# A change to a kernel

A Trainium2 kernel in raw Bass. Each change is traced through the code before it is run; then its result is given, and at the end why.

## The inputs

The reference program's inputs, by name, type and shape:

~~~text
x: float32 [3125, 128]
src: int32 [100000]
dst: int32 [100000]
edge_attr_64: float32 [100000, 64]
edge_type_16: int32 [100000]
L0_gnn_We1: float32 [320, 32]
L0_gnn_be1: float32 [32]
L0_gnn_We2: float32 [32, 128]
L0_gnn_be2: float32 [128]
L0_gnn_Wn1: float32 [256, 64]
L0_gnn_bn1: float32 [64]
L0_gnn_Wn2: float32 [64, 128]
L0_gnn_bn2: float32 [128]
L1_gnn_W: float32 [128, 128]
L1_gnn_a_src: float32 [4, 32]
L1_gnn_a_tgt: float32 [4, 32]
L2_gnn_W: float32 [128, 128]
L2_gnn_a_left: float32 [16, 8]
L2_gnn_a_right: float32 [16, 8]
L2_gnn_bias: float32 [128]
L3_gnn_bases: float32 [8, 128, 128]
L3_gnn_coefficients: float32 [16, 8]
L3_gnn_w_self: float32 [128, 128]
~~~

## The kernel

This version passes the check below. Parts that the changes do not touch are left out, as marked.

~~~python
import math
from contextlib import ExitStack
from itertools import chain
import concourse.bass as bass
from concourse import mybir
ALU = mybir.AluOpType
ACT = mybir.ActivationFunctionType
AX = mybir.AxisListType
F32 = mybir.dt.float32
I32 = mybir.dt.int32
BF16 = mybir.dt.bfloat16
SP, DVE, ACTE, PEE = mybir.EngineType.SP, mybir.EngineType.DVE, mybir.EngineType.Activation, mybir.EngineType.PE
F16 = mybir.dt.float16
P = 128
N_NODES = 3125
N_BINS = -(-N_NODES // P)
N_ROWS = N_BINS * P
FULL = N_NODES // P
LAST = N_NODES - FULL * P
D = 128
# ... lines 21 to 23 left out
TILES = 4
BLOCK = TILES * P
HALF_TILES = TILES // 2
HALF = HALF_TILES * P
UNROLL = 16
GROUP = 8
WIDE = 2 * GROUP
N_FULL = -(-N_EDGES // HALF)
N_MAIN = -(-N_EDGES // BLOCK)
N_EXTRA = N_BINS - 1
N_BLOCKS = N_MAIN + N_EXTRA // 2
N_HALVES = 2 * N_BLOCKS
EXTRA = 2 * N_MAIN
# ... lines 37 to 39 left out
N_REL, N_BASES = 16, 8
HID1, HID2 = 32, 64
IN_D = EDGE_D + HID1
EPS = 1e-5
BIG = 1e30
DW = 4
WORDS = 1024
N_TILES = N_BLOCKS * TILES
KEY_BIT, INDEX_BIT = 18, 2
# ... lines 49 to 52 left out
MIXED = IN_TURN = list(range(N_BLOCKS))
def real_halves(o):
    return [h for h in range(2) if o >= N_MAIN or 2 * o + h < N_FULL]
def real_tiles(o):
    return [t for t in range(TILES) if t // HALF_TILES in real_halves(o) and (o < N_MAIN or t % HALF_TILES == 0)]
def half_width(o):
    return P if o >= N_MAIN else HALF
# ... lines 60 to 67 stand in the diff
        for lag, fn in stages:
            if 0 <= k - lag < N_BLOCKS:
                fn(k - lag, (k - lag) // UNROLL, (k - lag) % UNROLL)
        if k >= first:
            next(extra, None)
    for _ in extra:
        pass
def pipeline(eng, stages, unroll=UNROLL):
    deepest = max(lag for lag, _ in stages)
    for step in range(N_BLOCKS + deepest):
        for lag, fn in stages:
            k = step - lag
            if 0 <= k < N_BLOCKS:
                fn(k, k // unroll, k % unroll)
class Shared:
    pass
class Chain:
    def __init__(self, eng, sem):
        self.eng, self.sem, self.n = eng, sem, 0
    def do(self, ins):
        self.n += 1
        ins.then_inc(self.sem, 1)
        self.eng.wait_ge(self.sem, self.n)
class Core:
# ... lines 92 to 100 left out
    def sb(self, name, shape, dt=F32):
        return self.ctx.enter_context(self.nc.sbuf_tensor(f"{self.tag}_{name}", shape, dt))
    def ps(self, name, shape=(P, 512)):
        return self.ctx.enter_context(self.nc.psum_tensor(f"{self.tag}_ps_{name}", list(shape), F32))
    def sem(self, name):
        self.taken.append(self.nc.alloc_semaphore(name=f"{self.tag}_s_{name}"))
        return self.taken[-1]
    def sems(self, name, n):
        return [self.sem(f"{name}{i}") for i in range(n)]
    def block(self):
        return self.ctx.enter_context(self.nc.Block())
def constants(nc, g):
    with Core(nc, "con") as c:
        s_c = c.sem("c")
# ... lines 115 to 163 left out
def block_tables(v, ch, g, sort, turn, bins_i, bins_f, starts):
# ... lines 165 to 173 left out
    yield v.sem_inc(s_row, 1)
# ... lines 175 to 196 left out
def source_words(v, g, s_ord, s_res, s_src):
# ... lines 198 to 207 left out
        ins = v.tensor_single_scalar(p_i[:, bit:bit + 1], p_i[:, 0:1], bit, ALU.logical_shift_right)
# ... lines 209 to 221 left out
    for _ in range(SRC_AT - 4):
        yield
    v.wait_ge(s_src, 48)
    src_i, dst_i, type_i, mixed = g.source
# ... lines 226 to 261 left out
def relation_weights(v, g, s_in, s_wall):
    v.wait_ge(s_in, 32)
    per_base = g.coef[:].rearrange("p (r b) -> p r b", b=N_BASES)
    wide, n = [D, 4, D], 0
# ... lines 266 to 278 left out
def sort_rows(v, ch, here, there, width):
    size = 2
    while size <= width:
# ... lines 282 to 286 left out
        here, there = there, here
        step = half // 2
        while step:
# ... lines 290 to 292 left out
            here, there = there, here
# ... lines 294 to 307 left out
def ordered_rows(v, g, s_ord, n):
    here, there = g.words_in[:].bitcast(F32), g.words[:].bitcast(F32)
    size = 2
    while size <= WORDS:
        step = size // 2
        while step:
# ... lines 314 to 316 left out
            here, there, step = there, here, step // 2
# ... lines 318 to 324 left out
    here, there = g.words[:].bitcast(F32), g.words_in[:].bitcast(F32)
    scratch = g.H[:].rearrange("p a f -> p (a f)")
    other, turned = scratch[:, 0:WORDS], scratch[:, WORDS:2 * WORDS]
# ... lines 328 to 348 left out
        here, there = there, here
# ... lines 350 to 357 left out
    here, there = g.words, g.words_in
# ... lines 359 to 375 left out
SORT_K = N_MAIN // 2
# ... lines 377 to 387 left out
        ins = v.scalar_tensor_tensor(sort.pick[:, a % PICKS, :], sort.rank[:], sort.base[0:SORT_P, a:a + 1],
                                     sort.in_bin[0], ALU.add, ALU.mult)
# ... lines 390 to 403 left out
    parts = [(g.rec_d[:, 2 * first:2 * n, :].rearrange("p (k t) w -> p k (t w)", t=HALF_TILES),
              dram[first * HALF:n * HALF, :].rearrange("(k p t) w -> p k (t w)", p=P, t=HALF_TILES))]
# ... lines 406 to 425 left out
        spare = c.sb("spare", [SORT_K, 12 * BLOCK + 1], I32)[:]
        mixed, tidy = (spare[:, n * BLOCK * DW:(n + 1) * BLOCK * DW].rearrange("p (e w) -> p e w", w=DW) for n in range(2))
# ... lines 428 to 439 left out
        ht, stage = c.sb("ht", [D, N_ROWS]), c.sb("stage", [P, N_BINS, HID1])
# ... lines 441 to 681 left out
THREE = [range(a, min(a + 3, N_BINS)) for a in range(0, N_BINS, 3)]
def span(bins):
    return slice(bins[0], bins[-1] + 1)
class Norm:
# ... lines 686 to 689 left out
        self.s_own, self.s_fin, self.s_var, self.s_std, self.s_rstd, self.s_h, self.s_shares = (
            c.sem(n) for n in "own fin var std rstd h shares".split())
    def begin(self, v):
        g = self.g
        self.ch = Chain(v, self.s_own)
# ... lines 695 to 704 left out
        g, ch, here = self.g, self.ch, span(THREE[n])
# ... lines 706 to 722 left out
    def add_shares(self, gp):
        for n, bins in enumerate(THREE):
            there = self.g.X[:, span(bins), :]
# ... lines 726 to 736 left out
        here = span(THREE[n])
        act.activation(self.g.std[:, here], self.mv[:, here, 1], ACT.Sqrt, bias=self.eps[:]).then_inc(self.s_std, 1)
    def scales(self, v, n):
        here = span(THREE[n])
# ... lines 741 to 758 left out
        mm = pe.transpose(p_t[n % len(p_t)][:, i * P:(i + 1) * P], g.H[:, a, :], g.ident[:])
# ... lines 760 to 764 left out
def attention_nodes(nc, g, layer, tables):
    heads = 4 if layer == 1 else 8
    f, wide = D // heads, D + 2 * heads
    with Core(nc, f"n{layer}") as c:
        norm = Norm(nc, c, g, layer)
        ht, w = c.sb("ht", [D, N_ROWS]), c.sb("w", [D, wide])
        prod = c.sb("prod", [D, 2, heads, f])
        whole = c.sb("stage", [P, N_BINS, tables.shape[-1]])
        stage = whole[:, :, 0:heads * (f + 1)].rearrange("p a (h f) -> p a h f", h=heads)
        p_t, p_m, p_w = [c.ps(f"t{i}") for i in range(2)], [c.ps(f"m{i}") for i in range(2)], c.ps("w")
        s_t, s_tc, s_w, s_wc, s_m, s_mc, s_row, s_one, s_prod = (
            c.sem(n) for n in "t tc w wc m mc row one prod".split())
        block = c.block()
        @block.vector
        def _(v):
# ... lines 780 to 783 left out
            rows = g.a1 if layer == 1 else g.a2
            order = "p s (h f) -> p s h f" if layer == 1 else "p s (f h) -> p s h f"
# ... lines 786 to 790 left out
            v.tensor_reduce(w[:, D:wide].rearrange("p (s h) -> p s h", s=2), prod[:], AX.X, ALU.add).then_inc(s_wc, 1)
# ... lines 792 to 799 left out
        def _(act):
            for n in range(len(THREE) + 3):
# ... lines 802 to 807 left out
                if 0 <= n - 3:
                    m, here = n - 3, span(THREE[n - 3])
                    act.wait_ge(s_m, m + 1)
                    made = p_m[m % 2][:, 0:len(THREE[m]) * wide].rearrange("p (a w) -> p a w", w=wide)
# ... lines 812 to 814 left out
                    act.copy(g.tgt[:, here, 0:heads], made[:, :, D + heads:wide]).then_inc(s_mc, 1)
        @block.tensor
        def _(pe):
            if layer == 2:
                pe.transpose(p_w[:, 0:D], g.w2[:], g.ident[:]).then_inc(s_w, 1)
# ... lines 820 to 834 left out
        def _(gp):
            if layer == 1:
                gp.memset(stage[:, :, :, f], 1.0).then_inc(s_one, 1)
            norm.clear(gp)
        @block.sync
        def _(sp):
            if layer == 1:
                sp.wait_ge(s_one, 1)
            rows = tables.rearrange("(a n) f -> n a f", a=N_BINS)
            for n in range(2, len(THREE), 3):
                here = slice(THREE[n - 2][0], THREE[n][-1] + 1)
                sp.wait_ge(s_mc, n + 1)
                sp.dma_start(rows[:, here, :], whole[:, here, :]).then_inc(s_row, 16)
# ... lines 848 to 850 left out
def ge(eng, sem, value):
    if isinstance(value, int) and value <= 0:
        return
    eng.wait_ge(sem, value)
AT_ONCE = 4
def halves_of(nc, engine, table, order, most):
    held = {}
    def read(halves):
        return nc.values_load_multi_w_load_instructions(
            table[0:1, halves], [engine], min_val=0, max_val=most,
            skip_runtime_bounds_check_because="the table is clipped to this range where it is made")[1]
    def two(k):
        o = order[k]
# ... lines 864 to 871 stand in the diff
    def two(o):
        e = 2 * (o - N_MAIN)
        return enumerate(nc.values_load_multi_w_load_instructions(
            table[0:1, e:e + 2], [engine], min_val=0, max_val=N_EDGES - P,
            skip_runtime_bounds_check_because="the table is clipped to this range where it is made")[1])
    return two
def tick(eng, sem):
    eng.sem_inc(sem, 1)
def gather_stage(gp, offsets, row, table, s_free, s_g, order, ready=None):
    def gather(k, q, b):
        ge(gp, s_free, k - (UNROLL - 1))
        if ready:
            ready(k)
        for t in real_tiles(order[k]):
            gp.indirect_dma_start(row[b][:, t, :], None, table,
                                  bass.IndirectOffsetOnAxis(offsets(order[k], t), axis=0)).then_inc(s_g[b], 16)
    return gather
def source_of(g, word=0):
    return lambda o, t: g.rec_d[:, o * TILES + t, word:word + 1]
def last_halves(v, ch, g, c):
    ends, odd = g.ends, g.odd[:]
    own, more, at = c.sb("own", [P, N_BINS]), c.sb("more", [P, N_EXTRA]), c.sb("at", [P, N_EXTRA])
# ... lines 894 to 902 left out
def edge_mlp(nc, g, args, edge_attr, edges_dram, rec_d_dram):
    with Core(nc, "mlp") as c:
        hot = [c.sb(f"hot{b}", [P, TILES, P]) for b in range(RING)]
        row = [c.sb(f"row{b}", [P, TILES, IN_D]) for b in range(UNROLL)]
# ... lines 907 to 918 left out
        s_g, s_tick = c.sems("g", UNROLL), c.sem("tick")
        (s_init, s_hot, s_turn, s_turned, s_dst, s_h1, s_h1r, s_em, s_emr, s_h2, s_h2r, s_nm, s_nmr,
         s_sum, s_acc) = (c.sem(n) for n in
                          "init hot turn turned dst h1 h1r em emr h2 h2r nm nmr sum acc".split())
        s_e, s_r, s_aim = c.sems("e", UNROLL), c.sems("r", LAPS), c.sems("aim", UNROLL)
        s_x = c.sems("x", N_BLOCKS - N_MAIN)
        s_loc, s_hot_t, s_q, s_neg, s_ord, s_res, s_src = (
            c.sem(n) for n in "loc hot_t q neg ord res src".split())
# ... lines 927 to 941 left out
        def _(gp):
            gp.sem_inc(s_init, 1)
# ... lines 944 to 956 left out
        def _(sp):
            unsorted = sp.value_load(g.unsorted[0:1, 0:1], min_val=0, max_val=1)
            starts = starts_of(nc, SP, g.start)
            def load_records(k, dram):
# ... lines 961 to 965 left out
                if 2 <= k < 2 + N_BLOCKS - N_MAIN:
                    extra = N_MAIN + k - 2
                    for h, start in starts(extra):
                        at = (2 * extra + h) * HALF_TILES
# ... lines 970 to 972 left out
            def load_run(k, q, b):
# ... lines 974 to 982 left out
                else:
                    for h in real_halves(o):
                        at, tiles = (2 * o + h) * HALF, slice(h * HALF_TILES, (h + 1) * HALF_TILES)
# ... lines 986 to 1012 left out
        def _(act):
            def turned(k, q, b):
                act.wait_ge(s_turn, k + 1)
                ge(act, s_h1, k - 1)
                wide = half_width(MIXED[k])
                act.copy(by_half(row_t[b % 2])[:, :, 0:wide], by_half(p_row)[0:IN_D, :, 0:wide]).then_inc(s_turned, 1)
            def h1_relu(k, q, b):
                act.wait_ge(s_h1, k + 1)
                ge(act, s_em, k - 1)
                wide = half_width(MIXED[k])
                act.activation(h1[b % 2][:, 0:wide], p_h1[0:2 * HID1, 0:wide], ACT.Relu).then_inc(s_h1r, 1)
            def em_relu(k, q, b):
                act.wait_ge(s_em, k + 1)
                ge(act, s_h2, k - 1)
                wide = half_width(MIXED[k])
                act.activation(by_half(em[b % 2])[:, :, 0:wide], p_em[:, :, 0:wide], ACT.Relu,
                               bias=g.be2[:]).then_inc(s_emr, 1)
            def h2_relu(k, q, b):
                act.wait_ge(s_h2, k + 1)
                ge(act, s_nm, k - 1)
                wide = half_width(MIXED[k])
# ... lines 1034 to 1036 left out
        def _(pe):
# ... lines 1038 to 1046 left out
            def sides(k):
                wide = half_width(MIXED[k])
                return [(n, slice(n * HALF, n * HALF + wide), p_h2[n * HID2:(n + 1) * HID2, 0:wide]) for n in range(2)]
            def firsts(k):
                wide = half_width(MIXED[k])
# ... lines 1052 to 1087 left out
            def mm_nm(k, q, b):
# ... lines 1089 to 1091 left out
                for t in range(2):
                    for n in range(2):
                        if n * HALF_TILES + t not in real_tiles(MIXED[k]):
                            continue
                        rows = slice(n * HID2, (n + 1) * HID2)
# ... lines 1097 to 1099 left out
            def mm_sum(k, q, b):
# ... lines 1101 to 1107 left out
                mm.then_inc(s_sum, 1)
            pipeline(pe, [(1, turn), (3, mm_h2), (2, mm_h1), (4, mm_sum), (2, mm_em), (3, mm_nm), (2, mm_q)])
        @block.vector
        def _(v):
# ... lines 1112 to 1115 left out
            v.sem_inc(s_init, 1)
            last_halves(v, ch, g, c)
            v.wait_ge(s_init, 2)
            def localize(k, q, b):
                o = MIXED[k]
                records(v)(k)
                target = g.rec_d[:, o * TILES:(o + 1) * TILES, 1].bitcast(F32).rearrange("p (h t) -> p h t", h=2)
                shift = g.shift[:, 2 * o:2 * o + 2].unsqueeze(2).broadcast_to([P, 2, HALF_TILES])
                v.tensor_tensor(target, target, shift, ALU.add).then_inc(s_loc, 1)
# ... lines 1125 to 1156 left out
RING = 4
# ... lines 1158 to 1166 left out
def bring_aims(sp, dst, starts, aim, o, s_aim):
    if o >= N_MAIN:
        for h, start in starts(o):
            sp.dma_start(aim[:, h * HALF:h * HALF + P], dst[bass.ds(start, P)].partition_broadcast(P)).then_inc(s_aim, 16)
    else:
        n = min(BLOCK, N_EDGES - o * BLOCK)
        sp.dma_start(aim[:, 0:n], dst[o * BLOCK:o * BLOCK + n].partition_broadcast(P)).then_inc(s_aim, 32)
def add_sum(nc, v, g, bin_of, p_sum, width, ring, s_sum, s_acc, s_tick):
    bins = halves_of(nc, DVE, bin_of, MIXED, N_BINS - 1)
    def fn(k, q, b):
        bank = p_sum if ring == 1 else p_sum[b % ring]
        tick(v, s_tick)
        both = bins(k)
        v.wait_ge(s_sum, k + 1)
        for h, a in both:
            ge(v, s_acc, 2 * k + h)
            there = g.acc[:, bass.ds(a, 1), 0:width]
            v.tensor_tensor(there, there, half_sum(bank, h, width).unsqueeze(1), ALU.add).then_inc(s_acc, 3 - len(both) if h == 0 else 1)
    return fn
WORD_RUNS = [(n, min(n + 32, EXTRA)) for n in range(0, EXTRA, 32)]
DECODED_FIRST, DECODE_EVERY = 3, 12
def word_run(g, n):
# ... lines 1189 to 1219 stand in the diff
        for b in range(N_BASES):
            ch.do(v.tensor_tensor(prod, one, per_base[:, b].unsqueeze(1).broadcast_to(wide), ALU.mult))
            ch.do(v.tensor_reduce(g.mixes[:, here, b], prod, AX.X, ALU.add))
def relation(nc, g, args, tables, out):
    with Core(nc, "rel") as c:
        norm = Norm(nc, c, g, 3)
        ht = g.rec_d[:].rearrange("p a w -> p (a w)").bitcast(F32)[:, 0:N_ROWS]
        ring, banks = 3, 4
        stage = c.sb("stage", [P, ring, N_REL * D])
        sort = Shared()
        sort.blocks_i = c.sb("blocks_i", [P, N_BINS], I32)
        sort.blocks, sort.upto, sort.step = (c.sb(n, [P, N_BINS]) for n in ("blocks", "upto", "step"))
        sort.past, sort.cols = c.sb("past", [N_BINS, EXTRA]), c.sb("cols", [N_BINS, 1])
        sort.odd, sort.start_f = c.sb("odd", [P, N_EXTRA]), c.sb("start_f", [P, N_EXTRA])
# ... lines 1234 to 1246 stand in the diff
                 for o in range(EARLY)]
        fours = [range(a, min(a + 4, N_BINS)) for a in range(0, N_BINS, 4)]
        p_acc, p_x = c.ps("acc", (P, len(fours) * 4 * D)), c.ps("x")
        bank = [p_acc[:, n * 512:(n + 1) * 512] for n in range(len(fours))]
        p_m, p_t, sort.p_total, sort.p_pos = bank[0:banks], bank[4:5], bank[5], bank[6]
# ... lines 1252 to 1258 stand in the diff
        runs = list(range(len(WORD_RUNS)))
        order = runs[:5] + [len(runs)] + runs[5:]
        def decoded(o):
            return order.index(len(runs) if o >= N_MAIN else 2 * o // 32) + 1
        @block.sync
        def _(sp):
            def words(n):
                sp.dma_start(*word_run(g, n)).then_inc(s_word[n], 16)
            words(0)
            by_node = g.tabh.rearrange("(a n) f -> n a f", a=N_BINS)
            by_bin = tables.rearrange("(a n r) f -> a n (r f)", a=N_BINS, n=P)
            for a in range(N_BINS):
                if a in (1, 2, 4):
                    n = (1, 2, 4).index(a)
                    here = slice(THREE[3 * n][0], THREE[3 * n + 2][-1] + 1)
                    sp.wait_ge(norm.s_h, 3 * n + 3)
                    sp.dma_start(by_node[:, here, :], g.H[:, here, :]).then_inc(s_row, 16)
                ge(sp, s_mc, copies(True, a, 3))
                sp.wait_ge(s_ma, copies(False, a, 3))
                sp.dma_start(by_bin[a], stage[:, a % ring, :]).then_inc(s_out[a % ring], 16)
                if a in (20, 22):
# ... lines 1280 to 1287 stand in the diff
                if bins[0] < last:
                    sp.dma_start(out[bins[0] * P:last * P, :].rearrange("(a b) f -> b a f", b=P),
                                 g.X[:, bins[0]:last, :]).then_inc(s_o, 16)
            sp.dma_start(out[FULL * P:N_NODES, :], g.X[0:LAST, FULL, :]).then_inc(s_o, 16)
            sp.wait_ge(s_o, 16 * len(fours))
            sp.wait_ge(s_row, 48)
        @block.gpsimd
        def _(gp):
            norm.add_shares(gp)
            gp.wait_ge(s_node_i, 1)
            gp.wait_ge(s_row, 48)
# ... lines 1299 to 1304 stand in the diff
                                          bass.IndirectOffsetOnAxis(node_i[:, at:at + 1], axis=0)).then_inc(s_early, 16)
# ... lines 1306 to 1319 stand in the diff
                if n < len(THREE):
                    norm.deviation(act, n)
                if 0 < n <= len(THREE):
                    norm.apply(act, n - 1)
            for n in range(5):
                scaled(n)
                if n == 1:
                    keep_three(act, ht, p_t, 0, s_t, s_tc)
            for a in range(N_BINS):
                if a >= ring:
                    act.wait_ge(s_out[a % ring], 16 * (a // ring))
                for part in range(4):
                    if not by_vector(a, part):
                        act.wait_ge(s_m, banks * a + part + 1)
                        act.copy(stage[:, a % ring, part * 512:(part + 1) * 512], p_m[part]).then_inc(s_ma, 1)
                scaled(2 * a + 5)
                scaled(2 * a + 6)
                if a % 3 == 1 and a // 3 + 1 < len(THREE):
# ... lines 1338 to 1340 left out
            for o in range(N_MAIN, N_BLOCKS):
                for h, start in starts(o):
                    at = (2 * o + h) * HALF_TILES
                    act.dma_start(g.word[:, at:at + 1], g.words_dram[bass.ds(start, P)].rearrange("(p t) -> p t", t=1)
                                  ).then_inc(s_word[-1], 16)
            def measure_gap(k):
                o = ORDER[k]
                ge(act, s_sum, k - (HOTS - 1))
                act.wait_ge(s_loc, decoded(o))
                for t in real_tiles(o):
                    at = o * TILES + t
                    ins = act.activation(hot[k % HOTS][:, t, :], g.iota[:], ACT.Square, scale=-1.0, bias=local[:, at:at + 1])
                ins.then_inc(s_gap, 1)
            def make_hot(k):
                act.wait_ge(s_gap, k + 1)
                there = hot[k % HOTS][:, tile_slice(ORDER[k]), :]
                act.activation(there, there, ACT.Relu, scale=-1.0, bias=1.0).then_inc(s_hot, 1)
# ... lines 1358 to 1363 left out
        def _(pe):
            pe.transpose(p_m[3][:, 0:D], g.w_self[:], g.ident[:]).then_inc(s_w, 1)
# ... lines 1366 to 1368 left out
            def product(a, part):
                if a:
                    vector = by_vector(a - 1, part)
                    pe.wait_ge(s_mc if vector else s_ma, copies(vector, a - 1, part))
                pe.matmul(p_m[part], ht[:, a * P:(a + 1) * P],
                          g.wall[:, 4 * part:4 * part + 4, :].rearrange("i r o -> i (r o)"),
                          start=True, stop=True).then_inc(s_m, 1)
            for a in range(N_BINS):
                pe.wait_ge(s_tc, a // 3 + 1)
                for part in range(4):
                    product(a, part)
                if a % 3 == 1 and a // 3 + 1 < len(THREE):
                    turn_three(pe, g, norm, p_t, a // 3 + 1, s_tc, s_t)
                if a == TURNS_AT:
                    table_turns(pe, g, sort, turn)
                if a == SUMS_AT:
                    table_sums(pe, g, sort, turn)
            pe.wait_ge(s_mc, copies(True, N_BINS - 1, 3))
            pe.wait_ge(s_ma, copies(False, N_BINS - 1, 3))
            pe.wait_ge(s_tabs, 1)
# ... lines 1389 to 1433 stand in the diff
            v.wait_ge(s_w, 1)
            v.tensor_copy(g.w_self[:], p_m[3][:, 0:D]).then_inc(s_wc, 1)
            norm.begin(v)
            norm.residual(v, 0)
            for n in range(len(THREE)):
                if n + 1 < len(THREE):
                    norm.residual(v, n + 1)
                v.wait_ge(norm.s_fin, n + 1)
                norm.scan(v, n)
# ... lines 1443 to 1448 stand in the diff
            later = source_tables(v, ch, g, sort, turn, bins_f, s_cnt)
            for a in range(N_BINS):
                first = True
                for part in range(4):
                    if by_vector(a, part):
                        v.wait_ge(s_m, banks * a + part + 1)
                        if first and a >= ring:
                            v.wait_ge(s_out[a % ring], 16 * (a // ring))
                        first = False
# ... lines 1458 to 1463 stand in the diff
            def decode(i):
                n = order[i]
                if n == len(runs):
                    v.wait_ge(s_word[-1], 16 * N_EXTRA)
                    halves, tiles = slice(EXTRA, N_HALVES), slice(HALF_TILES * EXTRA, HALF_TILES * N_HALVES, HALF_TILES)
                    each = 1
                else:
                    v.wait_ge(s_word[n], 16)
                    halves, each = slice(*WORD_RUNS[n]), HALF_TILES
                    tiles = slice(HALF_TILES * halves.start, HALF_TILES * halves.stop)
                v.tensor_scalar(g.index[:, tiles], g.word[:, tiles], INDEX_BIT, 0xFFFF, ALU.logical_shift_right,
                                ALU.bitwise_and).then_inc(s_ix, 1)
                v.tensor_single_scalar(number[:, tiles], g.word[:, tiles], KEY_BIT, ALU.logical_shift_right).then_inc(s_node, 1)
                v.wait_ge(s_node, i + 1)
                wide = [P, halves.stop - halves.start, each]
                v.tensor_tensor(local[:, tiles].rearrange("p (h t) -> p h t", t=each),
                                number[:, tiles].rearrange("p (h t) -> p h t", t=each),
# ... lines 1481 to 1515 stand in the diff
                v.tensor_tensor(g.X[:, here, :], g.X[:, here, :], p_acc[:, bins[0] * D:(bins[-1] + 1) * D].rearrange(
                    "p (a f) -> p a f", f=D), ALU.add).then_inc(s_sums, 1)
def three_parts(v, ch, parts, rest, x):
    ch.do(v.tensor_copy(parts[:, :, 0, :], x))
    ch.do(v.tensor_tensor(rest, x, parts[:, :, 0, :], ALU.subtract))
    ch.do(v.tensor_copy(parts[:, :, 1, :], rest))
    ch.do(v.tensor_tensor(rest, rest, parts[:, :, 1, :], ALU.subtract))
    ch.do(v.tensor_copy(parts[:, :, 2, :], rest))
def softmax_sum(nc, g, args):
    H, f = 4, D // 4
    W = H * (f + 1)
    ROW = W + H
    LANES = GROUP * H
    cells = [P, GROUP, TILES, H]
    with Core(nc, "gat") as c:
        rows = c.sb("row", [P, WIDE, TILES, ROW])
        aim = [c.sb(f"aim{b}", [P, BLOCK], I32) for b in range(RING)]
        hot_t = [c.sb(f"hot_t{b}", [P, BLOCK], BF16) for b in range(RING)]
# ... lines 1534 to 1536 left out
        parts, rest = c.sb("parts", [P, N_BINS, 3, H], BF16), c.sb("rest", [P, N_BINS, H])
        s_split, s_term, s_twice, s_begun, s_least, s_old = (c.sem(n) for n in "split term twice begun least old".split())
# ... lines 1539 to 1544 left out
        most = g.H[:].rearrange("p a f -> p (a f)")[:, 0:(N_HALVES + 1) * H].rearrange("p (n h) -> p n h", h=H)
# ... lines 1546 to 1554 left out
        s_g, s_aim, s_tick = c.sems("g", WIDE), c.sems("aim", RING), c.sem("tick")
        (s_init, s_hot_t, s_tgt, s_t, s_low, s_fifth, s_e, s_loc, s_lane, s_laned, s_run, s_top, s_back, s_less,
         s_wgt, s_msg, s_hot, s_sum, s_kept, s_most, s_arg, s_fade, s_part, s_scaled, s_mul, s_acc, s_gap, s_shown) = (
            c.sem(n) for n in ("init hot_t tgt t low fifth e loc lane laned run top back less wgt msg hot sum kept "
# ... lines 1559 to 1561 left out
        def side(b):
# ... lines 1563 to 1567 left out
        def at_end(fn):
            def stage(k, q, b):
# ... lines 1570 to 1593 left out
        def _(act):
            act.wait_ge(s_init, 2)
            bins = halves_of(nc, ACTE, g.bin_d, IN_TURN, N_BINS - 1)
            def bring_tgt(k, q, b):
                ge(act, s_t, k - (WIDE - 1))
                tick(act, s_tick)
                if k == 0:
                    act.wait_ge(s_split, 5)
# ... lines 1602 to 1604 left out
            def bring_local(k, n, b, q):
# ... lines 1606 to 1608 left out
                act.copy(local[:, side(b)], here.unsqueeze(3).broadcast_to([P, TILES, GROUP, H])).then_inc(s_loc, 1)
            def fifth_exp(k, n, b, q):
                act.wait_ge(s_low, n + 1)
                act.activation(low[:, side(b)], low[:, side(b)], ACT.Exp, bias=fifth[:]).then_inc(s_fifth, 1)
# ... lines 1613 to 1634 left out
            def keep_sum(k, q, b):
                act.wait_ge(s_sum, k + 1)
                ge(act, s_acc, 2 * (k - (WIDE - 1)))
                at = b % GROUP * 2
# ... lines 1639 to 1657 left out
        def _(pe):
            pe.wait_ge(s_init, 2)
            def take(k, q, b):
# ... lines 1661 to 1664 left out
                for t in range(TILES):
                    at = (t * GROUP + b % GROUP) * 3 * H
# ... lines 1667 to 1680 left out
            def back(k, n, b, q):
                ge(pe, s_wgt, n)
                pe.wait_ge(s_top, n + 1)
                for side_at, lane_from in enumerate((lane_top, lane_mark)):
                    for t in range(TILES):
                        at = (side_at * TILES + t) * LANES
# ... lines 1687 to 1700 left out
        def _(v):
# ... lines 1702 to 1755 left out
            def message(k, q, b):
                v.wait_ge(s_wgt, 2 * q + side(b) + 1)
                part = rows[:, b, :, 0:W].rearrange("p t (h f) -> p t h f", h=H)
# ... lines 1759 to 1765 left out
            def fades(k, n, b, q):
# ... lines 1767 to 1769 left out
                first = 2 * GROUP * n
                here = slice(first, first + 2 * GROUP)
                main = min(max(EXTRA - first, 0), 2 * GROUP)
# ... lines 1773 to 1825 left out
        here = g.X[:, span(bins), :]
        yield v.tensor_tensor(here, here, g.bias2[:].unsqueeze(1).broadcast_to([P, len(bins), D]), ALU.add)
def attention_sum(nc, g, args):
    heads, f = 8, D // 8
    W, T = heads * (f + 1), heads
    with Core(nc, "att") as c:
        hot = [c.sb(f"hot{b}", [P, TILES, P]) for b in range(UNROLL)]
        row = [c.sb(f"row{b}", [P, TILES, heads, f + 1]) for b in range(UNROLL)]
# ... lines 1834 to 1841 left out
        s_g, s_tick = c.sems("g", UNROLL), c.sem("tick")
        (s_hot, s_turn, s_turned, s_tgt, s_t, s_read, s_val, s_wgt, s_msg, s_sum, s_acc) = (
            c.sem(n) for n in "hot turn turned tgt t read val wgt msg sum acc".split())
        s_mrg, s_out, s_swap, s_iota, s_in, s_wall = (c.sem(n) for n in "mrg out swap iota in wall".split())
        g.bases, g.coef = c.sb("bases", [D, N_BASES, D]), c.sb("coef", [P, N_REL * N_BASES])
        g.part = c.sb("part", [D, 4, D])
# ... lines 1848 to 1934 left out
        def sb(name, shape, dt=F32):
            return ctx.enter_context(nc.sbuf_tensor(name, shape, dt))
        def dram(name, shape, dt=F32):
            return nc.dram_tensor(name, shape, dt).ap()
        g.ident, g.ones, g.earlier = sb("ident", [P, P]), sb("ones", [P, P]), sb("earlier", [P, P])
        g.iota, g.iota_blocks = sb("iota", [P, P]), sb("iota_blocks", [P, N_HALVES])
        g.rec_d = sb("rec_d", [P, HALF_TILES * N_HALVES, DW], I32)
        g.bin_d, g.bin_s = sb("bin_d", [1, N_HALVES], I32), sb("bin_s", [1, N_HALVES], I32)
        rec_d_dram = dram("rec_d_dram", [N_POS, DW], I32)
        g.words_dram = dram("words_dram", [P * WORDS], I32)
        g.words = sb("words", [P, WORDS], I32)
        g.words_in = sb("words_in", [P, WORDS], I32)
        g.word, g.index = g.words[:, 0:HALF_TILES * N_HALVES], g.words_in[:, 0:HALF_TILES * N_HALVES]
        g.sign, g.less_sign, g.turn_sign = sb("sign", [P, LEVELS + 1]), sb("less_sign", [P, LEVELS + 1]), sb("turn_sign", [P, LEVELS])
        g.start_s, g.shift_s = sb("start_s", [1, N_EXTRA], I32), sb("shift_s", [P, N_HALVES])
        g.iota_p, g.node, g.keep = sb("iota_p", [P, 1]), sb("node", [P, N_HALVES]), sb("keep", [P, N_HALVES])
# ... lines 1951 to 1953 left out
        g.seen, g.last = sb("seen", [P, N_EXTRA]), sb("last", [1, N_EXTRA], I32)
# ... lines 1955 to 1965 left out
        g.H, g.TMP = sb("H", [P, N_BINS, D]), sb("TMP", [P, N_BINS, D])
# ... lines 1967 to 1987 left out
def kernel(**inputs):
# ... lines 1989 to 1994 left out
    for short, name in _INS.items():
        a = _np.ascontiguousarray(inputs[name])
        arrays[f"in_{name}"] = a
        args[short] = nc.dram_tensor(f"in_{name}", a.shape, _mybir.dt.from_np(a.dtype), kind="ExternalInput").ap()
# ... lines 1999 to 2002 left out
~~~

## The check

Each version is built for the chip and then run in the instruction-level simulator with its race detector on. The run must end, and the outputs must be finite and agree with the reference within bounds. A version can fail by a data race, a semaphore race, a deadlock, NaN or inf, wrong values, a read of memory that it has not written, or a refusal by the build. The simulator fills memory that was never written with NaN and refuses most reads of bytes that still belong to an earlier tile.

## Change 1, to the kernel above

~~~diff
--- before.py
+++ after.py
@@ -60,8 +60,8 @@
 def tile_slice(o):
     tiles = real_tiles(o)
     return slice(0, tiles[-1] + 1, HALF_TILES if o >= N_MAIN else 1)
-def landed(order, k):
-    return 16 * sum(len(real_tiles(order[i])) for i in range(k % UNROLL, k + 1, UNROLL))
+def landed(order, k, ring=UNROLL):
+    return 16 * sum(len(real_tiles(order[i])) for i in range(k % ring, k + 1, ring))
 def unrolled(stages, extra, first):
     deepest = max(lag for lag, _ in stages)
     for k in range(N_BLOCKS + deepest):
@@ -864,8 +864,8 @@
         if o >= N_MAIN:
             return list(enumerate(read(slice(2 * o, 2 * o + 2))))
         at = o % AT_ONCE * 2
-        if at == 0:
-            held["main"] = read(slice(2 * o, 2 * (o + AT_ONCE)))
+        if held.get("of") != o // AT_ONCE:
+            held["of"], held["main"] = o // AT_ONCE, read(slice(2 * o - at, 2 * o - at + 2 * AT_ONCE))
         return [(h, held["main"][at + h]) for h in real_halves(o)]
     return two
 def starts_of(nc, engine, table):
@@ -1189,31 +1189,45 @@
     first, last = WORD_RUNS[n]
     return (g.word[:, HALF_TILES * first:HALF_TILES * last].rearrange("p (k t) -> p k t", t=HALF_TILES),
             g.words_dram[first * HALF:last * HALF].rearrange("(k p t) -> p k t", p=P, t=HALF_TILES))
-EARLY = 16
-CHUNKS = 9
-CHUNKS_AT, TAKEN_AT, SUMMED_AT = 2, 6, 16
-FOR_NORM = 4
+EARLY, OWN = 16, 10
+CHUNKS, TRIPLES = 8, 3
+UNITS, BEGIN_AT, SUM_LAG = 2, 2, 5
+FOR_NORM, PARTS_AT = 4, 14
 TURNS_AT, SUMS_AT = 12, 15
-HOTS = 8
+HOTS, OWN_HOTS, ROWS, MIDDLE = 6, 14, 10, N_NODES // 2
+def made_blocks():
+    every = (EARLY - 3) / OWN
+    own = {3 + int(n * every): [] for n in range(OWN)}
+    for n in range(OWN):
+        own[3 + int(n * every)].append(EARLY + n)
+    return [o for e in range(EARLY) for o in own.get(e, []) + [e]]
+MADE = made_blocks()
+def units_of(o):
+    return CHUNKS + (1 if o < EARLY else -(-N_BINS // TRIPLES))
 def source_order():
-    at = {SUMMED_AT + CHUNKS * e: e for e in range(EARLY)}
-    rest = iter(range(EARLY, N_BLOCKS))
+    at, units, last = {}, 0, 0
+    for o in MADE:
+        units += units_of(o)
+        last = max(last + 1, BEGIN_AT + -(-units // UNITS) + SUM_LAG)
+        at[last] = o
+    rest = iter(REST)
     return [at[k] if k in at else next(rest) for k in range(N_BLOCKS)]
-ORDER, REST = source_order(), list(range(EARLY, N_BLOCKS))
+REST = list(range(EARLY + OWN, N_BLOCKS))
+ORDER = source_order()
 def by_vector(a, part):
     return a >= FOR_NORM and part % 2 == 1
 def copies(vector, a, part):
     return sum(by_vector(*divmod(n, 4)) == vector for n in range(4 * a + part + 1))
 def early_coefs(v, ch, g, one, prod, kind_i, kind, coef, s_in):
-    word, most = g.word[:, 0:EARLY * TILES], EARLY * TILES // 2
+    word, most = g.word[:, 0:len(MADE) * TILES], len(MADE) * TILES // 4
     wide = [P, most, N_REL]
-    one, prod = (x.rearrange("p (t r) -> p t r", r=N_REL) for x in (one, prod))
+    one, prod = (x[:, 0:most * N_REL].rearrange("p (t r) -> p t r", r=N_REL) for x in (one, prod))
     per_base = coef[:].rearrange("p (r b) -> p b r", b=N_BASES)
     ch.do(v.tensor_scalar(kind_i[:], word, INDEX_BIT, N_REL - 1, ALU.logical_shift_right, ALU.bitwise_and))
     ch.do(v.tensor_copy(kind[:], kind_i[:]))
     ch.do(v.tensor_single_scalar(kind[:], kind[:], 1.0, ALU.add))
     v.wait_ge(s_in, 32)
-    for n in range(2):
+    for n in range(4):
         here = slice(n * most, (n + 1) * most)
         ch.do(v.tensor_tensor(one, g.iota[:, 0:N_REL].unsqueeze(1).broadcast_to(wide),
                               kind[:, here].unsqueeze(2).broadcast_to(wide), ALU.is_equal))
@@ -1234,13 +1248,19 @@
         bins_f = c.sb("bins_f", [P, N_HALVES])
         hot = [c.sb(f"hot{b}", [P, TILES, P]) for b in range(HOTS)]
         number, local = c.sb("number", [P, HALF_TILES * N_HALVES], I32), c.sb("local", [P, HALF_TILES * N_HALVES])
-        rows = c.sb("row", [P, UNROLL, TILES, D])
-        row = [rows[:, b] for b in range(UNROLL)]
+        rows = c.sb("row", [P, ROWS, TILES, D])
+        row = [rows[:, b] for b in range(ROWS)]
+        parts, columns = c.sb("parts", [P, N_BINS, 3, D], BF16), c.sb("columns", [P, N_BINS])
+        target = c.sb("target", [P, 2, BLOCK], F16)
+        spare = stage[:].rearrange("p n f -> p (n f)")
+        own_words = [spare[:, n * BLOCK:(n + 1) * BLOCK].bitcast(I32) for n in range(2)]
+        own_rows = [spare[:, n * BLOCK:(n + 1) * BLOCK].rearrange("p (t f) -> p t f", t=TILES) for n in range(2, 4)]
+        own_hots = [spare[:, 4 * BLOCK:].bitcast(BF16)[:, n * BLOCK:(n + 1) * BLOCK] for n in range(OWN_HOTS)]
         bases, coef = c.sb("bases", [D, N_BASES, D]), c.sb("coef", [P, N_REL * N_BASES])
         turned = c.sb("turned", [D, 2, BLOCK])
-        kind_i, kind = c.sb("kind_i", [P, EARLY * TILES], I32), c.sb("kind", [P, EARLY * TILES])
+        kind_i, kind = c.sb("kind_i", [P, len(MADE) * TILES], I32), c.sb("kind", [P, len(MADE) * TILES])
         node_i = c.sb("node_i", [P, EARLY * TILES], I32)
-        g.mixes = c.sb("mixes", [P, EARLY * TILES, N_BASES])
+        g.mixes = c.sb("mixes", [P, len(MADE) * TILES, N_BASES])
         homes = [home[:].rearrange("p a f -> p (a f)") for home in (g.TMP, g.acc, g.H)]
         each = N_ROWS // BLOCK
         early = [homes[o // each][:, o % each * BLOCK:(o % each + 1) * BLOCK].rearrange("p (t f) -> p t f", t=TILES)
@@ -1252,7 +1272,10 @@
         s_v, s_t, s_tc, s_w, s_wc, s_m, s_mc, s_ma, s_cnt, s_in, s_row, s_node_i, s_early, s_tabs = (
             c.sem(n) for n in "v t tc w wc m mc ma cnt in row node_i early tabs".split())
         s_out, turn = c.sems("out", ring), c.sems("turn", 4)
-        s_g, s_word = c.sems("g", UNROLL), c.sems("word", len(WORD_RUNS) + 1)
+        s_g, s_word = c.sems("g", ROWS), c.sems("word", len(WORD_RUNS) + 1)
+        s_own_word = c.sems("own_word", 2)
+        s_filled, s_parts, s_split, s_decoded, s_picks, s_took = (
+            c.sem(n) for n in "filled parts split decoded picks took".split())
         s_ix, s_gap, s_hot, s_sum, s_node, s_loc, s_sums, s_o, s_chunk, s_turned, s_part, s_mix = (
             c.sem(n) for n in "ix gap hot sum node loc sums o chunk turned part mix".split())
         block = c.block()
@@ -1280,8 +1303,20 @@
                     words((20, 22).index(a) + 1)
             sp.dma_start(coef[:], args["coefficients"].rearrange("r b -> (r b)").partition_broadcast(P)).then_inc(s_in, 16)
             sp.dma_start(bases[:], args["bases"].rearrange("b i o -> i b o")).then_inc(s_in, 16)
-            for n in runs[3:]:
+            for n in runs[3:5]:
                 words(n)
+            for n in range(ring):
+                sp.wait_ge(s_out[n], 16 * len(range(n, N_BINS, ring)))
+            def bring_words(n):
+                ge(sp, s_decoded, n - 1)
+                first = (EARLY + n) * BLOCK
+                sp.dma_start(own_words[n % 2], g.words_dram[first:first + BLOCK].partition_broadcast(P)).then_inc(s_own_word[n % 2], 16)
+            bring_words(0)
+            bring_words(1)
+            for n in runs[5:]:
+                words(n)
+            for n in range(2, OWN):
+                bring_words(n)
             for n, bins in enumerate(fours):
                 last = min(bins[-1] + 1, FULL)
                 sp.wait_ge(s_sums, n + 1)
@@ -1299,6 +1334,7 @@
             for o in range(EARLY):
                 if o == 2 * each:
                     gp.wait_ge(s_t, len(THREE))
+                    gp.wait_ge(s_parts, len(THREE))
                 for t in range(TILES):
                     at = o * TILES + t
                     gp.indirect_dma_start(early[o][:, t, :], None, g.tabh,
@@ -1306,14 +1342,14 @@
             for n in range(ring):
                 gp.wait_ge(s_out[n], 16 * len(range(n, N_BINS, ring)))
             for r, o in enumerate(REST):
-                if r >= UNROLL:
-                    gp.wait_ge(s_sum, ORDER.index(REST[r - UNROLL]) + 1)
+                if r >= ROWS:
+                    gp.wait_ge(s_sum, ORDER.index(REST[r - ROWS]) + 1)
                 gp.wait_ge(s_ix, decoded(o))
                 for t in real_tiles(o):
                     at = o * TILES + t
-                    gp.indirect_dma_start(row[r % UNROLL][:, t, :], None, tables,
+                    gp.indirect_dma_start(row[r % ROWS][:, t, :], None, tables,
                                           bass.IndirectOffsetOnAxis(g.index[:, at:at + 1], axis=0)
-                                          ).then_inc(s_g[r % UNROLL], 16)
+                                          ).then_inc(s_g[r % ROWS], 16)
         @block.scalar
         def _(act):
             def scaled(n):
@@ -1389,45 +1425,60 @@
             for a in range(N_BINS):
                 pe.matmul(p_acc[:, a * D:(a + 1) * D], ht[:, a * P:(a + 1) * P], g.w_self[:],
                           start=(a % 4 == 0), stop=True, skip_group_check=True)
-            rest_bins, early_bins = (halves_of(nc, PEE, g.bin_s, ORDER, N_BINS - 1) for _ in range(2))
+            rest_bins, early_bins, own_bins = (halves_of(nc, PEE, g.bin_s, ORDER, N_BINS - 1) for _ in range(3))
             def mm_sum(k):
                 o = ORDER[k]
-                both = (early_bins if o < EARLY else rest_bins)(k)
+                both = (early_bins if o < EARLY else own_bins if o in MADE else rest_bins)(k)
                 pe.wait_ge(s_hot, k + 1)
-                if o < EARLY:
-                    pe.wait_ge(s_part, (CHUNKS - 1) * (o + 1))
-                    here = early[o]
+                if o in MADE:
+                    pe.wait_ge(s_part, CHUNKS * (MADE.index(o) + 1))
+                    here = early[o] if o < EARLY else own_rows[o % 2]
                 else:
-                    r = o - EARLY
-                    pe.wait_ge(s_g[r % UNROLL], landed(REST, r))
-                    here = row[r % UNROLL]
+                    r = o - REST[0]
+                    pe.wait_ge(s_g[r % ROWS], landed(REST, r, ROWS))
+                    here = row[r % ROWS]
                 for h, a in both:
                     for t in real_tiles(o):
                         if t // HALF_TILES == h:
                             mm = pe.matmul(p_acc[:, bass.ds(a * D, D)], hot[k % HOTS][:, t, :], here[:, t, :],
                                            start=False, stop=True, skip_group_check=True)
                 mm.then_inc(s_sum, 1)
-            def chunk(n):
-                e, i = divmod(n, CHUNKS)
-                if i == 0:
-                    pe.wait_ge(s_early, 16 * TILES * (e + 1))
-                    ge(pe, s_part, (CHUNKS - 1) * e)
-                    for t in range(TILES):
-                        mm = pe.transpose(p_x[:, t * P:(t + 1) * P], early[e][:, t, :], g.ident[:])
-                else:
-                    t, side = divmod(i - 1, 2)
-                    pe.wait_ge(s_turned, e + 1)
-                    ge(pe, s_part, (CHUNKS - 1) * e + i - 1)
-                    mm = pe.matmul(p_x[:], turned[:, e % 2, t * P:(t + 1) * P],
-                                   bases[:, 4 * side:4 * side + 4, :].rearrange("i b o -> i (b o)"), start=True, stop=True)
-                mm.then_inc(s_chunk, 1)
+            def made():
+                for j, o in enumerate(MADE):
+                    ge(pe, s_part, CHUNKS * j)
+                    if o < EARLY:
+                        pe.wait_ge(s_early, 16 * TILES * (o + 1))
+                        for t in range(TILES):
+                            mm = pe.transpose(p_x[:, t * P:(t + 1) * P], early[o][:, t, :], g.ident[:])
+                        mm.then_inc(s_filled, 1)
+                        yield
+                    else:
+                        for a in range(N_BINS):
+                            n = (o - EARLY) * N_BINS + a
+                            pe.wait_ge(s_picks, n + 1)
+                            for part in range(3):
+                                mm = pe.matmul(p_x[:], parts[:, a, part, :], own_hots[n % OWN_HOTS],
+                                               start=(a == 0 and part == 0), stop=(a == N_BINS - 1 and part == 2))
+                            mm.then_inc(s_took, 1)
+                            if a % TRIPLES == TRIPLES - 1 or a == N_BINS - 1:
+                                yield
+                    pe.wait_ge(s_turned, j + 1)
+                    for i in range(CHUNKS):
+                        t, side = divmod(i, 2)
+                        ge(pe, s_part, CHUNKS * j + i)
+                        pe.matmul(p_x[:], turned[:, j % 2, t * P:(t + 1) * P],
+                                  bases[:, 4 * side:4 * side + 4, :].rearrange("i b o -> i (b o)"),
+                                  start=True, stop=True).then_inc(s_chunk, 1)
+                        yield
+            units = made()
             for k in range(N_BLOCKS):
                 mm_sum(k)
-                if k == CHUNKS_AT:
+                if k == BEGIN_AT:
                     pe.wait_ge(s_in, 32)
                     pe.wait_ge(s_mix, 1)
-                if 0 <= k - CHUNKS_AT < CHUNKS * EARLY:
-                    chunk(k - CHUNKS_AT)
+                if k >= BEGIN_AT:
+                    for _ in range(UNITS):
+                        next(units, None)
         @block.vector
         def _(v):
             ch = Chain(v, s_v)
@@ -1443,6 +1494,8 @@
                 if n:
                     norm.scales(v, n - 1)
             norm.scales(v, len(THREE) - 1)
+            ch.do(v.tensor_scalar(columns[:], g.iota_blocks[:, 0:N_BINS], float(P), -float(MIDDLE), ALU.mult, ALU.add))
+            ch.do(v.tensor_scalar(columns[:], columns[:], g.iota_p[:], None, ALU.add))
             v.wait_ge(s_word[0], 16)
             v.tensor_scalar(node_i[:], g.word[:, 0:EARLY * TILES], INDEX_BIT + 4, 0xFFF, ALU.logical_shift_right,
                             ALU.bitwise_and).then_inc(s_node_i, 1)
@@ -1458,6 +1511,12 @@
                         v.tensor_copy(stage[:, a % ring, part * 512:(part + 1) * 512], p_m[part]).then_inc(s_mc, 1)
                         if a >= len(THREE) - 1:
                             next(later, None)
+                if 0 <= a - PARTS_AT < len(THREE):
+                    n = a - PARTS_AT
+                    here, wide = span(THREE[n]), len(THREE[n])
+                    v.wait_ge(norm.s_h, n + 1)
+                    three_parts(v, ch, parts[:, here], turned[:, 0, 0:wide * D].rearrange("p (a f) -> p a f", f=D), g.H[:, here, :])
+                    v.sem_inc(s_parts, 1)
             for _ in later:
                 pass
             v.sem_inc(s_tabs, 1)
@@ -1481,35 +1540,66 @@
                                 g.shift_s[:, halves].unsqueeze(2).broadcast_to(wide), ALU.add).then_inc(s_loc, 1)
             mixed = Chain(v, s_mix)
             mixed.n = 1
-            def mix(n):
-                e, i = divmod(n, CHUNKS)
-                v.wait_ge(s_chunk, n + 1)
-                if i == 0:
-                    v.tensor_copy(turned[:, e % 2, :], p_x[:]).then_inc(s_turned, 1)
-                    return
-                t, side = divmod(i - 1, 2)
-                there = early[e][:, t, :]
-                for j in range(4):
-                    b = 4 * side + j
-                    share, part = g.mixes[:, e * TILES + t, b:b + 1], p_x[:, j * D:(j + 1) * D]
-                    if b == 0:
-                        ins = v.tensor_scalar(there, part, share, None, ALU.mult)
-                    else:
-                        ins = v.scalar_tensor_tensor(there, part, share, there, ALU.mult, ALU.add)
-                    if j < 3:
-                        mixed.do(ins)
-                ins.then_inc(s_part, 1)
-                v.wait_ge(s_part, (CHUNKS - 1) * e + i)
+            def own_hot(n):
+                v.wait_ge(s_own_word[n % 2], 16 * (n // 2 + 1))
+                word, there = own_words[n % 2], target[:, n % 2, :]
+                v.tensor_scalar(word, word, INDEX_BIT + 4, 0xFFF, ALU.logical_shift_right, ALU.bitwise_and).then_inc(s_split, 1)
+                v.wait_ge(s_split, n + 1)
+                v.tensor_single_scalar(there.rearrange("n (h t p) -> n h t p", h=2, t=HALF_TILES),
+                                       word.rearrange("n (h p t) -> n h t p", h=2, t=HALF_TILES),
+                                       -float(MIDDLE), ALU.add).then_inc(s_decoded, 1)
+                v.wait_ge(s_decoded, n + 1)
+                for a in range(N_BINS):
+                    at = n * N_BINS + a
+                    ge(v, s_took, at - OWN_HOTS + 1)
+                    v.tensor_scalar(own_hots[at % OWN_HOTS], there, columns[:, a:a + 1], None, ALU.is_equal).then_inc(s_picks, 1)
+                    if a % 5 == 4:
+                        yield
+            def mix(j, o):
+                if o < EARLY:
+                    v.wait_ge(s_filled, j + 1 - sum(x >= EARLY for x in MADE[:j]))
+                    rows_of = early[o]
+                else:
+                    v.wait_ge(s_took, (o - EARLY + 1) * N_BINS)
+                    rows_of = own_rows[o % 2]
+                    if o >= EARLY + 2:
+                        v.wait_ge(s_sum, ORDER.index(o - 2) + 1)
+                v.tensor_copy(turned[:, j % 2, :], p_x[:]).then_inc(s_turned, 1)
+                for i in range(CHUNKS):
+                    yield
+                    t, side = divmod(i, 2)
+                    v.wait_ge(s_chunk, CHUNKS * j + i + 1)
+                    there = rows_of[:, t, :]
+                    for x in range(4):
+                        b = 4 * side + x
+                        share, part = g.mixes[:, o * TILES + t, b:b + 1], p_x[:, x * D:(x + 1) * D]
+                        if b == 0:
+                            ins = v.tensor_scalar(there, part, share, None, ALU.mult)
+                        else:
+                            ins = v.scalar_tensor_tensor(there, part, share, there, ALU.mult, ALU.add)
+                        if x < 3:
+                            mixed.do(ins)
+                    ins.then_inc(s_part, 1)
+                    v.wait_ge(s_part, CHUNKS * j + i + 1)
+            def made():
+                for j, o in enumerate(MADE):
+                    if o >= EARLY:
+                        yield from own_hot(o - EARLY)
+                    yield from mix(j, o)
             for i in range(DECODED_FIRST):
                 decode(i)
             early_coefs(v, ch, g, p_x[:], turned[:, 0, :], kind_i, kind, coef, s_in)
             v.sem_inc(s_mix, 1)
+            units = made()
             for k in range(N_BLOCKS):
                 i = DECODED_FIRST + k // DECODE_EVERY
                 if k % DECODE_EVERY == 0 and i < len(order):
                     decode(i)
-                if 0 <= k - TAKEN_AT < CHUNKS * EARLY:
-                    mix(k - TAKEN_AT)
+                if k >= BEGIN_AT + SUM_LAG:
+                    for _ in range(UNITS):
+                        next(units, None)
+            for _ in units:
+                pass
             v.wait_ge(s_sum, N_BLOCKS)
             for bins in fours:
                 here = span(bins)
~~~

### Trace

1. The hunks in order.
 - `landed` takes a `ring`.
 - `halves_of` rereads its group of four when `held["of"]` changes.
 - New `MADE` and `units_of`; `source_order` and `REST` are rewritten. `early_coefs` covers 104 columns in four passes.
 - Buffers: `rows` 16 to 10 slots, `hot` 8 to 6, new `parts`, `columns`, `target`, and views of `stage` (`own_words`, `own_rows`, `own_hots`).
 - Semaphores: `s_g` has 10; new `s_own_word[2]`, `s_filled`, `s_parts`, `s_split`, `s_decoded`, `s_picks`, `s_took`.
 - SP: `bring_words`. Pool: a wait on `s_parts`, ring of 10. PE: `made()` on bank `p_x`. Vector: `columns`, `three_parts` per bin triple, `own_hot`, `mix`, `made()`.

2. `halves_of`. REST starts at block 26, where `at` is 4, so the old `at == 0` test would never have loaded. Now `held["of"]` is None against 6, and `read(slice(48, 56))` runs; index 4+h is half 52+h. For in-turn orders it reloads at the same places as before. `own_bins` sees 16..25 ascending. Correct.

3. `MADE` by hand: `every` = 1.3, keys 3,4,5,6,8,9,10,12,13,14. The list is 0,1,2,16,3,17,4,18,5,19,6,7,20,8,21,9,22,10,11,23,12,24,13,25,14,15. Units are 9 for an early block and 8+9=17 for an own one: 144+170 = 314. The last place is 2+157+5 = 164. N_EDGES is left out; the old order already needed more than 151 blocks, and WORDS = 1024 suggests an edge count above 65536 (about 100000 gives N_BLOCKS = 208). So 164 very likely fits.

4. Does PE finish a block's units before its sum? By the end of step k it has issued 2(k-1) units. Block 0 has 9 units and place 12; before step 12 there are 20. Block 16 ends at unit 44, place 29; 54 are issued. Every place carries the lag of 5. Closed.

5. Space in the views: `stage` is 3*2048 = 6144 floats. Words take 0..1023, rows 1024..2047, hots from 2048: 4096 floats are 8192 bf16, or 16 slots, and 14 are used. New SBUF: 19200+100+2048+320+1280 added, 4096+12288 removed, net about 6.6 KB per partition. The full total cannot be formed, because allocations are left out.

6. Who frees `stage`? SP waits every `s_out[n]` to its final count before `bring_words(0)`. Vector first waits `s_own_word[n % 2]`, so its writes to `own_hots` and `own_rows` follow the last table DMA. `bring_words(n)` waits `s_decoded >= n-1`, so the slot's previous reader has finished. For n=2 that is 1, after block 0's decode, which itself waited 16 on the same semaphore; the next 16 cannot mix with the first. Closed.

7. Decode layout. `g.word` is filled as `(k p t) -> p k t`, so position = 256h+2p+t. `own_hot` reads `n (h p t) -> n h t p` and writes `n (h t p)`, giving column 128*(2h+t)+p, what PE's `made` takes from `turned` as `t*P:(t+1)*P`. Nodes minus 1562 lie in -1562..1562, exact in fp16. `columns` is 128a-1562+p, matching `by_node`'s `(a n)`, provided `iota_blocks` counts from 0 (its filling is left out).

8. The take. `own_hots[at % 14]` is rewritten after `s_took >= at-13`; for at=14 that is 1, the release of slot 0. PE waits `s_picks >= n+1`. Both operands are bf16. `start` is true only at a=0, part 0, so the whole bank is overwritten, then 74 matmuls accumulate. The interleaved `mm_sum` goes to `p_acc`, other banks, so no `first_mm` falls on `p_x`. The Trainium skill states in its PSUM page that such clearing is confined to the bank. Vector reads `p_x` only after `s_took` reaches 25 per block. Closed.

9. Could padding rows of `g.H` poison the contraction over partitions, as zero times NaN is NaN? Rows 53..127 of bin 24 come from `norm.apply`, whose inputs are left out. The passing code already runs the full [128,128] block through `pe.transpose` and multiplies all columns of `ht` without NaN on the way, and those rows are normalised with EPS. No fault shows.

10. `parts`. Vector at a=14..22 waits `norm.s_h` n+1; `scaled` reaches n=9 by a=2, so no stall. `rest` is `turned[:, 0, 0:384]`, used only by Vector then. `ch.do` waits each completion, then `s_parts` rises. Pool waits `s_parts >= 9` before block 12 gathers into `g.H` (each = 6). PE reads `parts` after `s_tabs`. Ordered.

11. Chunk counting. PE chunk i of block j waits `s_part >= 8j+i`; Vector waits `s_chunk >= 8j+i+1`. `s_filled` needs j+1 minus the own blocks before j: for MADE[4]=3 it is 4, and PE has filled 0,1,2,3. `turned[j % 2]` is rewritten after all eight chunks of j-2 were waited for. `own_rows[o % 2]` is rewritten after `s_sum` for o-2.

12. Can that `s_sum` wait deadlock? For o=18, PE first needs `s_turned` at unit 89, step 2+44 = 46. ORDER.index(16) is 29, already issued. Later pairs keep the same distance, about 15 steps. No cycle.

13. Vector's units number 16*8+10*13 = 258 against PE's 314, so Vector may be blocked while PE is at a later step. Does PE then need a decode Vector has not reached? At Vector step 60 nine entries are decoded, up to block 127; PE would be near step 67, block at most 93, with ten ahead for gathers. At 119, thirteen entries reach block 191; PE is near 139, about block 144. The margin holds. SP issues `runs[5:]` before it can block on `s_decoded`.

14. Ring of 10: gather r waits the sum of REST[r-10]; `landed(REST, r, ROWS)` sums the same slot. `early_coefs`: 104/4 = 26, 26*16 = 416 columns of `p_x` and `turned`; runs 0 and 1 hold the 104 columns and are waited for in `decode`. A size-changing bitcast, one more register reader on PE, and space remain unseen.

15. Weighing: no printed line gives a race, a cycle or a wrong index. The riskiest new access is Vector's reuse of `stage`, closed by SP's `s_out` waits ahead of `bring_words(0)`. Build refusal over space is the main remaining risk. The forecast is a pass.

Verdict before the run: it passes the check (chance of passing: 77 in 100).

### Result

The version passed the check. It also gave the right result on a Trainium2 chip.

## Why change 1 passed

A near version failed with a semaphore race:

~~~text
SemaphoreRace: DVE (I-97262) waits for semaphore $155 rel_s_own_word >= 16, which can be met by SP (I-85308) (incremented it to 16) and also by SP (I-85309) (incremented it to 32): on hardware the wait may pass after either.
~~~

From that version to this one:

~~~diff
--- before.py
+++ after.py
@@ -1274,6 +1274,7 @@
         s_out, turn = c.sems("out", ring), c.sems("turn", 4)
         s_g, s_word = c.sems("g", ROWS), c.sems("word", len(WORD_RUNS) + 1)
-        s_filled, s_parts, s_split, s_own_word, s_decoded, s_picks, s_took = (
-            c.sem(n) for n in "filled parts split own_word decoded picks took".split())
+        s_own_word = c.sems("own_word", 2)
+        s_filled, s_parts, s_split, s_decoded, s_picks, s_took = (
+            c.sem(n) for n in "filled parts split decoded picks took".split())
         s_ix, s_gap, s_hot, s_sum, s_node, s_loc, s_sums, s_o, s_chunk, s_turned, s_part, s_mix = (
             c.sem(n) for n in "ix gap hot sum node loc sums o chunk turned part mix".split())
@@ -1310,5 +1311,5 @@
                 ge(sp, s_decoded, n - 1)
                 first = (EARLY + n) * BLOCK
-                sp.dma_start(own_words[n % 2], g.words_dram[first:first + BLOCK].partition_broadcast(P)).then_inc(s_own_word, 16)
+                sp.dma_start(own_words[n % 2], g.words_dram[first:first + BLOCK].partition_broadcast(P)).then_inc(s_own_word[n % 2], 16)
             bring_words(0)
             bring_words(1)
@@ -1541,5 +1542,5 @@
             mixed.n = 1
             def own_hot(n):
-                v.wait_ge(s_own_word, 16 * (n + 1))
+                v.wait_ge(s_own_word[n % 2], 16 * (n // 2 + 1))
                 word, there = own_words[n % 2], target[:, n % 2, :]
                 v.tensor_scalar(word, word, INDEX_BIT + 4, 0xFFF, ALU.logical_shift_right, ALU.bitwise_and).then_inc(s_split, 1)
~~~

The easiest place to break was the pair of word loads that SP issues back to back. `bring_words(0)` and `bring_words(1)` both leave before Vector has decoded anything, since `ge(sp, s_decoded, n - 1)` returns at once for values of 0 or less. Two DMAs are then in flight together.

In the near version both raised one `s_own_word`, and Vector waited for `16 * (n + 1)`. The message shows that wait at 16 being met by SP's I-85308 or by I-85309. The Trainium skill's DMA page gives the reason: a DMA raises its semaphore in parts as its engines finish, so the second load's early increments can fill the first load's count while part of its data has not landed. It asks for one semaphore per in-flight slot.

The passing version has `s_own_word = c.sems("own_word", 2)`, and load n raises `s_own_word[n % 2]`. Two loads on one semaphore are never in flight together: load 2 needs `s_decoded` at 1, and Vector gives that increment only after `v.wait_ge(s_own_word[n % 2], 16 * (n // 2 + 1))` for n = 0 saw the full 16. Load n needs `s_decoded` at n-1, which is the decode of block n-2 in the same slot. The same wait keeps the load from overwriting words still being read.

The trace in hindsight. The forecast was right. Step 6 decided it: it takes `bring_words(2)`, finds the wait on `s_decoded` at 1 and concludes that "the next 16 cannot mix with the first", which is the kind of mixing that failed the near version, there between loads 0 and 1.

Step 12 is off in "Later pairs keep the same distance, about 15 steps": its own figures give 46 - 29 = 17, and by the printed order the later pairs lie 16 to 21 steps apart. Its conclusion of no cycle stands.

Steps 3 and 13 rested on a guessed edge count, and steps 5 and 9 left the space total and the padding rows open because of left-out lines. The pass settles for this build that it fits, that no NaN reaches the outputs and that the schedule ends.

To carry over. When DMAs are issued ahead into a ring of slots, check that each slot has its own semaphore and that the next load on it is issued only after a wait for the full count of the previous one, or after the increments that such a wait counts.
